# A change to a kernel

A Trainium2 kernel in raw Bass. Each change is traced through the code before it is run; then its result is given, and at the end why.

## The inputs

The reference program's inputs, by name, type and shape:

~~~text
x: float32 [50000, 128]
src: int32 [25000]
dst: int32 [25000]
L0_gnn_W1: float32 [128, 256]
L0_gnn_b1: float32 [256]
L0_gnn_W2: float32 [256, 128]
L0_gnn_b2: float32 [128]
L1_gnn_W_msg: float32 [128, 128]
L1_gnn_b_msg: float32 [128]
L1_gnn_W_att: float32 [256, 1]
L1_gnn_b_att: float32 [1]
L1_gnn_W_ih: float32 [384, 128]
L1_gnn_b_ih: float32 [384]
L1_gnn_W_hh: float32 [384, 128]
L1_gnn_b_hh: float32 [384]
L1_gnn_gamma: float32 [128]
L1_gnn_beta: float32 [128]
~~~

## The kernel

This version passes the check below. Parts that the changes do not touch are left out, as marked.

~~~python
from contextlib import ExitStack
import concourse.bass as bass
import numpy as np
from concourse import mybir
N = 50000
E = 25000
D = 128
P = 128
J = 4
GN = J * P
NG = -(-N // GN)
NP = NG * GN
NT = NG * J
TAIL = N - (NG - 1) * GN
U = 4
KEPT = 54
FREE = NG - KEPT
HS = 7
HU = 2 * HS
ET = -(-E // P)
EP = ET * P
EL = EP + P
QC = 4
QT = NT // QC
DM = D + 2
PAD_DST = 65535
SKIP = 1 << 20
SURE = 1e30
LN_EPS = 1e-5
BN_EPS = 1e-5
ALU = mybir.AluOpType
ACT = mybir.ActivationFunctionType
AX_X = mybir.AxisListType.X
F32 = mybir.dt.float32
I32 = mybir.dt.int32
F16 = mybir.dt.float16
BF16 = mybir.dt.bfloat16
class Group:
    def __init__(self, i, c, kept=None):
        self.i, self.c = i, c
        self.index = i * U + c
        self.fixed = isinstance(i, int)
        self.kept = self.index >= FREE if self.fixed else kept
    def slot(self, k):
        return self.c % k
    def done(self):
        return self.i * U + (self.c + 1)
    def freed(self, k):
        return self.i * U + (self.c + 1 - k)
    def dma(self, k, n=1):
        return self.i * (16 * n * (U // k)) + 16 * n * (self.c // k + 1)
    def dma_freed(self, k, n=1):
        return self.i * (16 * n * (U // k)) + 16 * n * (self.c // k)
def groups_of_slot(u, k):
    return len(range(u, NG, k))
def wait_all_dmas(eng, slots, n=1, groups=NG):
    for u, sem in enumerate(slots):
        eng.wait_ge(sem, 16 * n * len(range(u, groups, len(slots))))
def wait(eng, sem, value):
    if isinstance(value, int) and value <= 0:
        return
    eng.wait_ge(sem, value)
def in_register(eng, value):
    return value if isinstance(value, int) else eng.to_reg(value)
def run_pass(eng, step, lag, kept_only=False):
    def at(i, u, kept=None):
        def group_of(stage_lag):
            g = Group(i, u - stage_lag, kept)
            return None if g.fixed and not (FREE if kept_only else 0) <= g.index < NG else g
        return group_of
    first, border, last = -(-(lag + U) // U), FREE // U, NG // U
    if not kept_only:
        for t in range(first * U):
            step(at(t // U, t % U))
        with eng.Fori(first, border) as i:
            for u in range(U):
                step(at(i, u, False))
    for t in range(border * U, (border + first) * U):
        step(at(t // U, t % U))
    with eng.Fori(border + first, last) as i:
        for u in range(U):
            step(at(i, u, True))
    for t in range(last * U, NG + lag):
        step(at(t // U, t % U))
def build_gnn(nc, x, src, dst, w1, b1, w2, b2, wmsg, bmsg, watt, batt, wih, bih, whh, bhh, gamma, beta, out):
    ctx = ExitStack()
    with ctx:
        def sb(name, shape, dt=F32):
            return ctx.enter_context(nc.sbuf_tensor(name, shape, dt))
        def sem(name):
            return ctx.enter_context(nc.semaphore(name))
        def sems(name, k):
            return [sem(f"{name}{u}") for u in range(k)]
        XP = nc.dram_tensor("XP", [NG, P, J * D], F32).ap()
        G2 = nc.dram_tensor("G2", [NG, P, J * D], F32).ap()
        MT = nc.dram_tensor("MT", [NG, P, J * DM], F32).ap()
        SUM = nc.dram_tensor("SUM", [NG, P, J * D], F32).ap()
        SUMM = nc.dram_tensor("SUMM", [NG, P, J * DM], F32).ap()
        OWN = nc.dram_tensor("OWN", [NG, P, J * D], F32).ap()
        YT = nc.dram_tensor("YT", [NG, P, GN], F32).ap()
        HT = nc.dram_tensor("HT", [NG, P, GN], F32).ap()
        AD = nc.dram_tensor("AD", [NG, P, J], F32).ap()
        xp_rows = XP.rearrange("g p (j d) -> (g p j) d", d=D)
        g2_rows = G2.rearrange("g p (j d) -> (g p j) d", d=D)
        mt_rows = MT.rearrange("g p (j d) -> (g p j) d", d=DM)
        sum_rows = SUM.rearrange("g p (j d) -> (g p j) d", d=D)
        summ_rows = SUMM.rearrange("g p (j d) -> (g p j) d", d=DM)
        def group_of_table(table, g):
            return table[bass.ds(g.index, 1)].rearrange("a p n -> (a p) n")
        bank = [ctx.enter_context(nc.psum_tensor(f"bank{b}", [P, 512], F32)) for b in range(8)]
        bank_r, bank_n = (bank[2], bank[6]), (bank[5], bank[7])
        ident = sb("ident", [P, P])
        ones = sb("ones", [P, P])
        scale_diag = sb("scale_diag", [P, P])
        before = sb("before", [P, P])
        after = sb("after", [P, P])
        col_n = sb("col_n", [P, P])
        part_n = sb("part_n", [P, 1])
        tile_h = sb("tile_h", [P, NT], F16)
        tile_base = sb("tile_base", [P, NT])
        sum_row = sb("sum_row", [P, NT])
        w1_sb = sb("w1_sb", [P, 2 * P])
        w2_sb = sb("w2_sb", [P, 2, D])
        wm_sb = sb("wm_sb", [P, DM])
        wih_sb = sb("wih_sb", [P, 3 * D])
        whh_sb = sb("whh_sb", [P, 3 * D])
        b1_sb = sb("b1_sb", [P, 2])
        bih_sb = sb("bih_sb", [P, 3])
        bhh_sb = sb("bhh_sb", [P, 3])
        brz_sb = sb("brz_sb", [P, 2])
        gb_sb = sb("gb_sb", [P, 2])
        batt_sb = sb("batt_sb", [P, 1])
        b2_row = sb("b2_row", [P, D])
        bm_row = sb("bm_row", [P, DM])
        eps_sb = sb("eps_sb", [P, 2])
        ROWI = sb("ROWI", [P, NT], I32)
        LOC = sb("LOC", [P, NT])
        DINV = sb("DINV", [P, NT])
        slow = sb("slow", [P, 1])
        fast = sb("fast", [P, 1])
        slow_i = sb("slow_i", [P, 1], I32)
        def several(name, n, shape, dt=F32):
            return [sb(f"{name}{u}", shape, dt) for u in range(n)]
        zeros = sb("zeros", [P, J * DM])
        e_src = sb("e_src", [P, ET], I32)
        e_dst = sb("e_dst", [P, ET], I32)
# ... lines 147 to 160 left out
        def two(name, shape, dt=F32):
            return [sb(f"{name}{u}", shape, dt) for u in range(2)]
# ... lines 163 to 165 left out
        loc_g = several("loc_g", 2, [P, J])
        la = several("la", 2, [P, J])
        lg = several("lg", 2, [P, J])
        att = several("att", 2, [P, J])
        ad_out = several("ad_out", 4, [P, J])
        st6 = several("st6", 4, [P, J, 6])
        st_s = several("st_s", 4, [P, J])
        st_d = several("st_d", 4, [P, J])
        st_v = several("st_v", 4, [P, J])
        st_q = several("st_q", 4, [P, J])
        st_r = several("st_r", 4, [P, J])
        st_m = several("st_m", 4, [P, J])
        hsum = sb("hsum", [P, NG])
        hsq = sb("hsq", [P, NG])
        bn = sb("bn", [P, 8])
        gath = several("gath", 4, [P, J, DM])
        onehot = several("onehot", 2, [P, J, P])
        keep = sb("keep", [P, KEPT * GN])
        def kept(g, at=0, n=GN):
            return keep[:, bass.ds((g.index - FREE) * GN + at, n)]
        first_steps = ExitStack()
        def early(name, shape, dt=F32):
            return first_steps.enter_context(nc.sbuf_tensor(name, shape, dt))
        dst_e = early("dst_e", [P, ET], I32)
        src_e = early("src_e", [P, ET], I32)
        hi_i = early("hi_i", [P, ET], I32)
        lo_i = early("lo_i", [P, ET], I32)
        hi_f = early("hi_f", [P, ET])
        lo_f = early("lo_f", [P, ET])
        oh_hi = early("oh_hi", [P, HS, NT], BF16)
        oh_lo = early("oh_lo", [P, HS, P], BF16)
        cnt = early("cnt", [P, NT])
        deg = early("deg", [P, NT])
        root = early("root", [P, NT])
        t_a = early("t_a", [P, NT])
        t_b = early("t_b", [P, NT])
        tile_cnt = early("tile_cnt", [P, QC])
        start_i = early("start_i", [P, QC], I32)
        win_src = early("win_src", [P, QC, P], I32)
        win_dst = early("win_dst", [P, QC, P], I32)
        win_t = early("win_t", [P, QC, P], I32)
        win_u = early("win_u", [P, QC, P], I32)
        win_sf = early("win_sf", [P, QC, P])
        win_df = early("win_df", [P, QC, P])
        held = early("held", [P, 1])
        first_steps.close()
        pages = several("page", 28, [P, J * DM])[::-1]
        def names(*counts):
            left = iter(pages)
            return [[next(left)[:, 0:GN] for _ in range(n)] for n in counts]
        s_x, s_o = names(4, 4)
        a_x, a_xb, a_v, a_s, a_T, a_h0, a_h1, a_g, a_r = names(4, 4, 2, 2, 2, 2, 2, 4, 4)
        n_r, n_z, n_y, n_T = names(4, 4, 4, 4)
        n_m = pages[16:20]
        c_y, c_ad, c_h, c_a, c_r, c_z, c_u, c_n, c_t, c_d, c_e, c_sq, c_junk = names(4, 4, 4, 2, 2, 2, 2, 2, 1, 1, 2, 1, 1)
        o_h, o_y, o_t, o_o = names(4, 4, 4, 4)
        loaded = sem("loaded")
        w_loaded = sem("w_loaded")
        consts = sem("consts")
        zeroed = sem("zeroed")
        oh_ready = sem("oh_ready")
        oh_used = sem("oh_used")
        deg_plus = sem("deg_plus")
        rooted = sem("rooted")
        cnt_copied = sem("cnt_copied")
        tile_cnts = sem("tile_cnts")
        tile_cnts_sb = sem("tile_cnts_sb")
        starts = sem("starts")
        starts_sb = sem("starts_sb")
        windows = sem("windows")
        windows_f = sem("windows_f")
        windows_T = sem("windows_T")
        held_rows = sem("held_rows")
# ... lines 239 to 242 left out
        def gathered(n, g):
            return g.dma(4, J) + 16 * J * n * groups_of_slot(g.slot(4), 4)
# ... lines 245 to 261 left out
        W_LOADS = 15
        CONSTS = 9
        CLEARS = 1
        def general_clear(sp, n, table, width):
            flag = sp.value_load(slow_i[0:1, 0:1], min_val=0, max_val=1)
            with sp.If(flag > 0):
                with sp.Fori(0, NG) as g:
                    sp.dma_start(table[bass.ds(g, 1)].rearrange("a p n -> (a p) n"), zeros[:, 0:J * width])\
                      .then_inc(gen["clear"], 16)
        def general_pool(pool, n, rows, sums, width):
            q = gen
            flag = pool.value_load(slow_i[0:1, 0:1], min_val=0, max_val=1)
            with pool.If(flag > 0):
                pool.wait_ge(q["clear"], 16 * NG * (n + 1))
                last_row = pool.to_reg(NP - 1)
                with pool.Fori(0, ET) as t:
                    tiles = in_register(pool, t + (n * ET + 1))
                    pool.wait_ge(ready, 1)
                    pool.wait_ge(q["idx"], tiles)
                    pool.indirect_dma_start(e_msg[:, 0:width], None, rows, bass.IndirectOffsetOnAxis(ap=one_src[:, 0:1], axis=0),
                                            bounds_check=last_row, oob_is_err=False).then_inc(q["rows"], 16)
                    pool.indirect_dma_start(e_sum[:, 0:width], None, sums, bass.IndirectOffsetOnAxis(ap=one_tab[:, 0:1], axis=0),
                                            bounds_check=last_row, oob_is_err=False).then_inc(q["rows2"], 16)
                    if n == 2:
                        pool.indirect_dma_start(e_tgt[:, 0:width], None, rows, bass.IndirectOffsetOnAxis(ap=one_tab[:, 0:1], axis=0),
                                                bounds_check=last_row, oob_is_err=False).then_inc(q["attd"], 16)
                    pool.wait_ge(ready, 1)
                    pool.wait_ge(q["new"], tiles)
                    pool.indirect_dma_start(sums, bass.IndirectOffsetOnAxis(ap=one_out[:, 0:1], axis=0), e_new[:, 0:width], None,
                                            bounds_check=last_row, oob_is_err=False).then_inc(q["out"], 16)
                pool.wait_ge(q["out"], 16 * ET * (n + 1))
        def general_act(act, n):
            flag = act.value_load(slow_i[0:1, 0:1], min_val=0, max_val=1)
            with act.If(flag > 0):
                q = gen
                with act.Fori(0, ET) as t:
                    act.wait_ge(q["msg"], t + 1)
                    nc.scalar.activation(e_att[:, 1:2], e_att[:, 0:1], ACT.Sigmoid, bias=batt_sb[:, 0:1]).then_inc(q["att"], 1)
        def general_tensor(pe, n, width):
            flag = pe.value_load(slow_i[0:1, 0:1], min_val=0, max_val=1)
            q = gen
            with pe.If(flag > 0):
                with pe.Fori(0, ET) as t:
                    pe.wait_ge(q["idx"], t + (n * ET + 1))
                    nc.tensor.transpose(bank[5][:, 0:P], e_col[:], ident[:]).then_inc(q["colT"], 1)
                    pe.wait_ge(q["same"], t + (n * ET + 1))
                    nc.tensor.matmul(bank[6][:, 0:width], e_same[:], e_msg[:, 0:width], start=True, stop=True).then_inc(q["prod"], 1)
        def general_vector(dve, n, width, link):
            flag = dve.value_load(slow_i[0:1, 0:1], min_val=0, max_val=1)
            q = gen
            with dve.If(flag > 0):
                with dve.Fori(0, ET) as t:
                    nc.vector.tensor_copy(one_src[:], e_src[:, bass.ds(t, 1)])
                    nc.vector.tensor_copy(one_tab[:], e_dst[:, bass.ds(t, 1)])
                    nc.vector.tensor_copy(one_f[:, 0:1], e_dstf[:, bass.ds(t, 1)])
                    nc.vector.tensor_scalar(e_col[:], ones[:], e_dstf[:, bass.ds(t, 1)], None, ALU.mult).then_inc(q["idx"], 1)
                    dve.wait_ge(q["colT"], t + (n * ET + 1))
                    dve.wait_ge(q["idx"], t + (n * ET + 1))
                    nc.vector.tensor_scalar(e_same[:], bank[5][:, 0:P], one_f[:, 0:1], None, ALU.is_equal).then_inc(q["place"], 1)
                    dve.wait_ge(q["place"], t * 3 + (3 * n * ET + 1))
                    nc.vector.tensor_tensor_reduce(e_junk[:], e_same[:], after[:], 1.0, 0.0, ALU.mult, ALU.add, one_f[:, 1:2])\
# ... lines 323 to 328 left out
                    if n == 2:
# ... lines 330 to 332 left out
                        dve.wait_ge(q["att"], t + 1)
                        nc.vector.tensor_scalar(e_msg[:, 0:width], e_msg[:, 0:width], e_att[:, 1:2], None, ALU.mult).then_inc(q["same"], 1)
                    else:
                        dve.wait_ge(q["place"], t * 3 + (3 * n * ET + 3))
# ... lines 337 to 346 left out
        def _(sp):
# ... lines 348 to 361 left out
            with sp.Fori(0, KEPT) as i:
                sp.dma_start(keep[:, bass.ds(i * GN, GN)], x[bass.ds(i + FREE, 1)].rearrange("a p n -> (a p) n")).then_inc(kept_in, 16)
            def scale(group_of):
                if (g := group_of(0)) and not g.kept:
                    k = g.slot(4)
                    wait(sp, s_done, g.freed(4))
                    sp.dma_start(s_x[k], group_of_table(x, g)).then_inc(s_in[k], 16)
                if g := group_of(3):
                    k = g.slot(4)
                    done, half = in_register(sp, g.done()), in_register(sp, g.done() - FREE)
                    wait(sp, s_done, done)
                    if g.kept:
                        wait(sp, s_half, half)
                    sp.dma_start(group_of_table(XP, g), s_o[k]).then_inc(s_st[k], 16)
# ... lines 376 to 379 left out
            def conv(group_of):
                if (g := group_of(0)) and not g.kept:
                    k = g.slot(4)
                    wait(sp, a_xbs, g.freed(4))
                    sp.dma_start(a_x[k], group_of_table(x, g)).then_inc(a_in[k], 16)
                if g := group_of(6):
                    k = g.slot(4)
                    wait(sp, a_gs, g.done())
                    sp.dma_start(group_of_table(G2, g), a_g[k]).then_inc(a_st[k], 16)
                    wait(sp, a_rs, g.done())
                    sp.dma_start(group_of_table(OWN, g), a_r[k]).then_inc(a_st[k], 16)
# ... lines 391 to 409 left out
            def gru(group_of):
                if g := group_of(0):
                    k = g.slot(4)
                    wait(sp, c_las, g.freed(4))
                    sp.dma_start(c_ad[k], AD[bass.ds(g.index, 1)].rearrange("a p j -> a (p j)").to_broadcast([P, GN]))\
                      .then_inc(c_ina[k], 16)
                if g := group_of(2):
# ... lines 417 to 419 left out
                    sp.dma_start(c_y[k], group_of_table(YT, g)).then_inc(c_iny[k], 16)
                if (g := group_of(7)) and not g.kept:
                    k = g.slot(4)
                    wait(sp, c_hh, g.done())
                    sp.dma_start(group_of_table(HT, g), c_h[k]).then_inc(c_st[k], 16)
            run_pass(sp, gru, 7)
            wait_all_dmas(sp, c_st, 1, FREE)
            sp.wait_ge(c_sqs, NG)
            def final(group_of):
                if g := group_of(0):
                    k = g.slot(4)
                    if not g.kept:
                        wait(sp, o_tr, g.freed(4))
                        sp.dma_start(o_h[k], group_of_table(HT, g)).then_inc(o_inh[k], 16)
                    wait(sp, o_q, g.freed(4))
                    if g.kept:
                        wait(sp, o_tr, g.freed(4))
                    sp.dma_start(o_y[k], group_of_table(YT, g)).then_inc(o_iny[k], 16)
                if g := group_of(7):
                    k = g.slot(4)
                    wait(sp, o_oo, g.done())
                    sp.dma_start(group_of_table(out, g), o_o[k]).then_inc(o_st[k], 16)
            run_pass(sp, final, 7)
            wait_all_dmas(sp, o_st)
        @block.gpsimd
        def _(pool):
            exact = dict(allow_small_or_imprecise_dtypes=True)
            nc.gpsimd.iota(tile_h[:], [[1, NT]], base=0, channel_multiplier=0, **exact).then_inc(consts, 1)
            nc.gpsimd.iota(col_n[:], [[1, P]], base=0, channel_multiplier=0, **exact).then_inc(consts, 1)
            nc.gpsimd.iota(part_n[:], [[0, 1]], base=0, channel_multiplier=1, **exact).then_inc(consts, 1)
            nc.gpsimd.iota(tile_base[:], [[P, NT]], base=0, channel_multiplier=0, **exact).then_inc(consts, 1)
            nc.gpsimd.iota(sum_row[:], [[GN, NG], [1, J]], base=0, channel_multiplier=J, **exact).then_inc(consts, 1)
            nc.gpsimd.memset(ones[:], 1.0).then_inc(consts, 1)
            pool.wait_ge(consts, 6)
            for m, op, base, step in ((ident, ALU.is_equal, 0, -1), (before, ALU.is_gt, 0, 1)):
                nc.gpsimd.affine_select(out=m[:], in_=ones[:], compare_op=op, fill=0.0, base=base,
                                        pattern=[[step, P]], channel_multiplier=-step).then_inc(consts, 1)
            nc.gpsimd.affine_select(out=after[:], in_=ones[:], compare_op=ALU.is_gt, fill=0.0, base=0,
                                    pattern=[[-1, P]], channel_multiplier=1).then_inc(consts, 1)
            pool.wait_ge(starts_sb, 1)
            for arr, win in ((src, win_src), (dst, win_dst)):
                flat = arr.rearrange("(a b) -> a b", b=1)
                for c in range(QC):
                    nc.gpsimd.indirect_dma_start(win[0:QT, c, :], None, flat,
                                                 bass.IndirectOffsetOnAxis(ap=start_i[0:QT, c:c + 1], axis=0)).then_inc(windows, 16)
            def gathers(n, table, sum_table, width, used_rows):
                last_row = pool.to_reg(NP - 1)
                def step(group_of, rows):
                    g = group_of(0)
                    k = g.slot(4)
                    pair = rowi[k // 2]
                    copied = in_register(pool, g.i * (U // 2) + (g.c // 2 + 1) + n * (NG // 2))
                    used = in_register(pool, g.freed(4))
                    if k % 2 == 0:
                        reads = in_register(pool, gathered(n, g) - 16 * J)
# ... lines 475 to 477 left out
                        wait(pool, landed[k + 1], reads2)
                        nc.gpsimd.tensor_copy(pair[:], ROWI[:, bass.ds(g.index * J, 2 * J)]).then_inc(idx, 1)
                    pool.wait_ge(ready, 1)
                    if k % 2 == 0:
                        wait(pool, idx, copied)
                    wait(pool, used_rows, used)
                    for j in range(J):
                        nc.gpsimd.indirect_dma_start(gath[k][:, j, 0:width], None, rows,
                                                     bass.IndirectOffsetOnAxis(ap=pair[:, k % 2 * J + j:k % 2 * J + j + 1], axis=0),
                                                     bounds_check=last_row, oob_is_err=False).then_inc(landed[k], 16)
                flag = pool.value_load(slow_i[0:1, 0:1], min_val=0, max_val=1)
                with pool.If(flag < 1):
                    run_pass(pool, lambda group_of: step(group_of, table), 0)
                with pool.If(flag > 0):
                    run_pass(pool, lambda group_of: step(group_of, sum_table), 0)
                for u in range(4):
# ... lines 494 to 507 left out
        def _(act):
# ... lines 509 to 513 left out
            def scale(group_of):
                if g := group_of(0):
                    k = g.slot(4)
                    wait(act, s_done, g.freed(4))
                    if g.kept:
                        wait(act, s_half, g.freed(4) - FREE)
                    nc.scalar.activation(scl[k][:], DINV[:, bass.ds(g.index * J, J)], ACT.Copy).then_inc(s_dd, 1)
                    if not g.kept:
                        wait(act, s_in[k], g.dma(4))
# ... lines 523 to 579 left out
            def gru(group_of):
# ... lines 581 to 613 left out
                if g := group_of(5):
                    k = g.slot(4)
                    wait(act, c_hh, g.done())
                    wait(act, c_sqs, g.done() - 1)
                    n = TAIL if g.fixed and g.index == NG - 1 else GN
                    nc.scalar.activation(c_sq[0][:, 0:n], kept(g, 0, n) if g.kept else c_h[k], ACT.Square,
                                         accum_out=hsq[:, bass.ds(g.index, 1)]).then_inc(c_sqs, 1)
            act.wait_ge(bn_ok, 1)
            run_pass(act, gru, 5)
# ... lines 623 to 626 left out
            def final(group_of):
                if g := group_of(3):
                    k = g.slot(4)
                    wait(act, o_var, g.done())
                    nc.scalar.activation(st_q[k][:], st_v[k][:], ACT.Sqrt, bias=eps_sb[:, 0:1], scale=1.0 / D).then_inc(o_root, 1)
                if g := group_of(4):
                    k = g.slot(4)
                    wait(act, o_rs, g.done())
                    wait(act, o_st[k], g.dma_freed(4))
                    for j in range(J):
                        last = nc.scalar.activation(o_o[k][:, j * D:(j + 1) * D], bank[k][:, j * D:(j + 1) * D], ACT.Identity,
                                                    bias=st_m[k][:, j:j + 1], scale=st_r[k][:, j:j + 1])
                    last.then_inc(o_oo, 1)
            run_pass(act, final, 4)
        @block.vector
        def _(dve):
            count = [0]
            def link(ins):
                count[0] += 1
                ins.then_inc(dchain, 1)
                dve.wait_ge(dchain, count[0])
            nc.vector.memset(bm_row[:, D:DM], 0.0).then_inc(zeroed, 1)
            nc.vector.memset(eps_sb[:, 0:1], LN_EPS)
            link(nc.vector.memset(eps_sb[:, 1:2], BN_EPS))
            dve.wait_ge(loaded, 32)
            nc.vector.tensor_scalar(hi_i[:], dst_e[:], 7, None, ALU.logical_shift_right)
            link(nc.vector.tensor_scalar(lo_i[:], dst_e[:], P - 1, None, ALU.bitwise_and))
            nc.vector.tensor_copy(hi_f[:], hi_i[:])
            link(nc.vector.tensor_copy(lo_f[:], lo_i[:]))
            dve.wait_ge(consts, CONSTS)
            def one_hots(i):
                for c in range(HU):
                    if c % 2 == 0:
                        wait(dve, oh_used, i * HU + (c + 2 - HS))
                    s = c % HS
                    nc.vector.tensor_scalar(oh_hi[:, s, :], tile_h[:], hi_f[:, bass.ds(i * HU + c, 1)], None, ALU.is_equal)
                    nc.vector.tensor_scalar(oh_lo[:, s, :], tile_h[:, 0:P], lo_f[:, bass.ds(i * HU + c, 1)], None, ALU.is_equal)\
                      .then_inc(oh_ready, 1)
            one_hots(0)
            with dve.Fori(1, ET // HU) as i:
                one_hots(i)
            dve.wait_ge(oh_used, ET)
            nc.vector.tensor_scalar(deg[:], bank[0][:, 0:NT], 1.0, None, ALU.add).then_inc(deg_plus, 1)
            nc.vector.tensor_copy(cnt[:], bank[0][:, 0:NT]).then_inc(cnt_copied, 1)
            dve.wait_ge(rooted, 1)
            dve.wait_ge(deg_plus, 1)
            link(nc.vector.reciprocal(DINV[:], root[:]))
            link(nc.vector.tensor_tensor(t_a[:], DINV[:], DINV[:], ALU.mult))
            link(nc.vector.tensor_tensor(t_b[:], t_a[:], deg[:], ALU.mult))
            link(nc.vector.tensor_scalar(t_a[:], t_b[:], -0.5, 1.5, ALU.mult, ALU.add))
            nc.vector.tensor_tensor(DINV[:], DINV[:], t_a[:], ALU.mult).then_inc(dinv_ready, 1)
            dve.wait_ge(tile_cnts, 1)
            nc.vector.tensor_copy(tile_cnt[0:QT, :], bank[1][0:QT, 0:QC]).then_inc(tile_cnts_sb, 1)
            dve.wait_ge(starts, 1)
            nc.vector.tensor_copy(start_i[0:QT, :], bank[2][0:QT, 0:QC]).then_inc(starts_sb, 1)
            dve.wait_ge(windows, 16 * 2 * QC)
            q = slice(0, QT)
            def table_row(to, of, tmp):
                link(nc.vector.tensor_scalar(to, of, P - 1, 2, ALU.bitwise_and, ALU.logical_shift_left))
                link(nc.vector.tensor_scalar(tmp, of, 7, J - 1, ALU.logical_shift_right, ALU.bitwise_and))
                link(nc.vector.tensor_tensor(to, to, tmp, ALU.bitwise_or))
                link(nc.vector.tensor_scalar(tmp, of, 9, 9, ALU.logical_shift_right, ALU.logical_shift_left))
                link(nc.vector.tensor_tensor(to, to, tmp, ALU.bitwise_or))
            table_row(win_t[q], win_src[q], win_u[q])
            nc.vector.tensor_copy(win_sf[q], win_t[q])
            nc.vector.tensor_copy(win_df[q], win_dst[q]).then_inc(windows_f, 1)
            dve.wait_ge(windows_T, 1)
            link(nc.vector.tensor_tensor(LOC[:], bank[4][:, 0:NT], tile_base[:], ALU.subtract))
            link(nc.vector.tensor_scalar(t_a[:], LOC[:], 0.0, None, ALU.is_ge))
            link(nc.vector.scalar_tensor_tensor(t_b[:], LOC[:], float(P), t_a[:], ALU.is_lt, ALU.mult))
            nc.vector.tensor_reduce(held[:], t_b[:], AX_X, ALU.add).then_inc(held_rows, 1)
            link(nc.vector.scalar_tensor_tensor(t_a[:], t_b[:], -float(SKIP), bank[3][:, 0:NT], ALU.mult, ALU.add))
            link(nc.vector.tensor_scalar(t_a[:], t_a[:], float(SKIP), None, ALU.add))
            dve.wait_ge(held_sum, 1)
            nc.vector.tensor_scalar(slow[:], bank[5][:, 0:1], float(E), None, ALU.not_equal)
            nc.vector.tensor_scalar(slow_i[:], bank[5][:, 0:1], float(E), None, ALU.not_equal)
            link(nc.vector.tensor_scalar(fast[:], bank[5][:, 0:1], float(E), None, ALU.is_equal))
            link(nc.vector.tensor_scalar(t_b[:], sum_row[:], slow[:, 0:1], None, ALU.mult))
            link(nc.vector.scalar_tensor_tensor(ROWI[:], t_a[:], fast[:, 0:1], t_b[:], ALU.mult, ALU.add))
            link(nc.vector.tensor_scalar(held[:], part_n[:], slow[:, 0:1], None, ALU.mult))
            link(nc.vector.tensor_scalar(LOC[:], LOC[:], fast[:, 0:1], held[:, 0:1], ALU.mult, ALU.add))
            dve.wait_ge(w_loaded, 16 * W_LOADS)
            nc.vector.tensor_tensor(brz_sb[:], bih_sb[:, 0:2], bhh_sb[:, 0:2], ALU.add).then_inc(bn_ok, 1)
            table_row(e_src[:], src_e[:], hi_i[:])
            table_row(e_dst[:], dst_e[:], hi_i[:])
            nc.vector.tensor_copy(e_rowf[:], e_dst[:])
            link(nc.vector.tensor_copy(e_dstf[:], dst_e[:]))
# ... lines 714 to 716 left out
            def scale(group_of):
                if g := group_of(0):
                    k = g.slot(4)
                    wait(dve, s_dd, g.done())
                    wait(dve, s_st[k], g.dma_freed(4))
                    for j in range(3):
                        last = nc.vector.tensor_scalar(s_o[k][:, j * D:(j + 1) * D], kept(g, j * D, D),
                                                       scl[k][:, j:j + 1], None, ALU.mult)
                    last.then_inc(s_half, 1)
            dve.wait_ge(kept_in, 16 * KEPT)
            run_pass(dve, scale, 0, kept_only=True)
            general_vector(dve, 0, D, link)
            wait_all_dmas(dve, s_st)
            tile_of_slot = col_n[:].unsqueeze(1).to_broadcast([P, J, P])
            row_b2 = b2_row[:].unsqueeze(1).to_broadcast([P, J, D])
            def by_tile(rows):
                return rows.rearrange("p (j d) -> p j d", j=J)
            def one_hot(g, used, made):
                wait(dve, used, g.freed(2))
                nc.vector.tensor_tensor(onehot[g.slot(2)][:], tile_of_slot,
                                        LOC[:, bass.ds(g.index * J, J)].unsqueeze(2).to_broadcast([P, J, P]),
                                        ALU.is_equal).then_inc(made, 1)
            def conv(group_of):
                if g := group_of(0):
                    one_hot(g, a_agg, a_oh)
                if g := group_of(1):
                    k = g.slot(4)
                    wait(dve, a_scaled, g.freed(4))
                    nc.vector.tensor_copy(scl[k][:], DINV[:, bass.ds(g.index * J, J)]).then_inc(s_dd, 1)
                    if not g.kept:
                        wait(dve, a_in[k], g.dma(4))
# ... lines 748 to 756 left out
                if g := group_of(5):
                    k = g.slot(4)
                    nc.vector.tensor_copy(scl2[k][:], DINV[:, bass.ds(g.index * J, J)]).then_inc(n_dd, 1)
                    wait(dve, a_out, g.done())
                    wait(dve, a_st[k], g.dma_freed(4, 2))
# ... lines 762 to 779 left out
            def norm(group_of):
# ... lines 781 to 791 left out
                if g := group_of(0):
                    one_hot(g, n_agg, n_oh)
                    k = g.slot(4)
                    wait(dve, n_zz, g.freed(4))
                    nc.vector.tensor_copy(scl2[k][:], DINV[:, bass.ds(g.index * J, J)]).then_inc(n_dd, 1)
                if g := group_of(6):
                    k = g.slot(4)
# ... lines 799 to 815 left out
            def row_stats(g, rows_of, s6, used):
                k = g.slot(4)
                wait(dve, used, g.freed(4))
                for j in range(J):
                    last = nc.vector.bn_stats(st6[k][:, j, :], rows_of(j))
                last.then_inc(s6, 1)
# ... lines 822 to 847 left out
            def gru(group_of):
                if g := group_of(1):
                    one_hot(g, c_agg, c_oh)
                if g := group_of(0):
                    k = g.slot(2)
                    wait(dve, c_las, g.freed(2))
                    nc.vector.tensor_copy(loc_g[k][:], LOC[:, bass.ds(g.index * J, J)]).then_inc(c_dd, 1)
                if g := group_of(3):
                    k = g.slot(2)
# ... lines 857 to 862 left out
                if g := group_of(0):
# ... lines 864 to 868 left out
                    for j in range(J):
                        last = nc.vector.scalar_tensor_tensor(c_junk[0][:, j * P:(j + 1) * P], col_n[:], loc_g[k][:, j:j + 1],
                                                              by_row[:, :, j:j + 1].rearrange("p n a -> p (n a)"), ALU.is_equal, ALU.mult,
                                                              accum_out=la[k][:, j:j + 1])
                    last.then_inc(c_las, 1)
# ... lines 874 to 891 left out
                if g := group_of(4):
# ... lines 893 to 897 left out
                    if not g.kept:
                        wait(dve, c_st[g.slot(4)], g.dma_freed(4))
                        wait(dve, c_sqs, g.freed(4))
                    n = TAIL if g.fixed and g.index == NG - 1 else GN
                    if n < GN:
                        nc.vector.tensor_tensor(kept(g, n, GN - n), c_e[k][:, n:GN], c_n[k][:, n:GN], ALU.add)
                    h = kept(g, 0, n) if g.kept else c_h[g.slot(4)]
                    nc.vector.scalar_tensor_tensor(h, c_e[k][:, 0:n], 1.0, c_n[k][:, 0:n], ALU.mult, ALU.add,
                                                   accum_out=hsum[:, bass.ds(g.index, 1)]).then_inc(c_hh, 1)
            run_pass(dve, gru, 4)
            dve.wait_ge(c_sqs, NG)
            dve.wait_ge(c_hh, NG)
            nc.vector.tensor_reduce(bn[:, 0:1], hsum[:], AX_X, ALU.add)
            link(nc.vector.tensor_reduce(bn[:, 1:2], hsq[:], AX_X, ALU.add))
            link(nc.vector.tensor_scalar(bn[:, 0:1], bn[:, 0:1], 1.0 / N, None, ALU.mult))
            link(nc.vector.tensor_tensor(bn[:, 4:5], bn[:, 0:1], bn[:, 0:1], ALU.mult))
            link(nc.vector.scalar_tensor_tensor(bn[:, 4:5], bn[:, 1:2], 1.0 / N, bn[:, 4:5], ALU.mult, ALU.subtract))
            nc.vector.tensor_scalar(bn[:, 2:3], bn[:, 4:5], 0.0, None, ALU.max).then_inc(bn_v, 1)
            dve.wait_ge(bn_r, 1)
            link(nc.vector.reciprocal(bn[:, 4:5], bn[:, 3:4]))
            link(nc.vector.tensor_tensor(bn[:, 5:6], gb_sb[:, 0:1], bn[:, 4:5], ALU.mult))
            link(nc.vector.tensor_tensor(bn[:, 7:8], bn[:, 5:6], bn[:, 0:1], ALU.mult))
            link(nc.vector.tensor_tensor(bn[:, 6:7], gb_sb[:, 1:2], bn[:, 7:8], ALU.subtract))
            nc.vector.tensor_scalar(scale_diag[:], ident[:], bn[:, 5:6], None, ALU.mult).then_inc(bn_ok, 1)
            wait_all_dmas(dve, c_st, 1, FREE)
            def final(group_of):
                if g := group_of(2):
                    k = g.slot(4)
                    wait(dve, o_tr, g.done())
                    row_stats(g, lambda j: bank[k][:, j * D:(j + 1) * D], o_s6, o_oo)
                normaliser(group_of(2), group_of(3), o_s6, o_sd, o_root, o_dq, o_var, o_rs)
                if g := group_of(0):
                    k = g.slot(4)
                    wait(dve, o_tr, g.freed(4))
                    if g.kept:
                        nc.vector.tensor_scalar(o_t[k], kept(g), bn[:, 5:6], bn[:, 6:7], ALU.mult, ALU.add).then_inc(o_q, 1)
                    else:
                        wait(dve, o_iny[k], g.dma(4))
                        nc.vector.tensor_scalar(o_t[k], o_y[k], bn[:, 6:7], None, ALU.add).then_inc(o_q, 1)
            run_pass(dve, final, 3)
        @block.tensor
        def _(pe):
            def count_edges(i, first, last):
                for c in range(HU):
                    pe.wait_ge(oh_ready, i * HU + (c + 1))
                    nc.tensor.matmul(bank[0][:, 0:NT], oh_lo[:, c % HS, :], oh_hi[:, c % HS, :], start=first and c == 0,
                                     stop=last and c == HU - 1, skip_group_check=True).then_inc(oh_used, 1)
            count_edges(0, True, False)
            with pe.Fori(1, ET // HU - 1) as i:
                count_edges(i, False, False)
            count_edges(ET // HU - 1, False, True)
            pe.wait_ge(consts, CONSTS)
            pe.wait_ge(cnt_copied, 1)
            for c in range(QC):
                last = nc.tensor.matmul(bank[1][0:QT, c:c + 1], cnt[:, c * QT:(c + 1) * QT], ones[:, 0:1], start=True, stop=True)
            last.then_inc(tile_cnts, 1)
            pe.wait_ge(tile_cnts_sb, 1)
            for c in range(QC):
                for b in range(c):
                    nc.tensor.matmul(bank[2][0:QT, c:c + 1], ones[0:QT, 0:QT], tile_cnt[0:QT, b:b + 1], start=(b == 0), stop=False)
                last = nc.tensor.matmul(bank[2][0:QT, c:c + 1], before[0:QT, 0:QT], tile_cnt[0:QT, c:c + 1], start=(c == 0), stop=True)
            last.then_inc(starts, 1)
            pe.wait_ge(windows_f, 1)
            for win, b in ((win_sf, 3), (win_df, 4)):
                for c in range(QC):
                    last = nc.tensor.transpose(bank[b][:, c * QT:(c + 1) * QT], win[0:QT, c, :], ident[0:QT, 0:QT])
            last.then_inc(windows_T, 1)
            pe.wait_ge(held_rows, 1)
            nc.tensor.matmul(bank[5][:, 0:1], ones[:], held[:], start=True, stop=True).then_inc(held_sum, 1)
            pe.wait_ge(w_loaded, 16 * W_LOADS)
            pe.wait_ge(ready, 1)
            general_tensor(pe, 0, D)
            def sums(n, g, made, agg):
                k = g.slot(2)
                wait(pe, made, g.done())
                wait(pe, landed[g.slot(4)], gathered(n, g))
                for j in range(J):
                    last = nc.tensor.matmul(bank[k][:, j * D:(j + 1) * D], onehot[k][:, j, :], gath[g.slot(4)][:, j, 0:D],
                                            start=True, stop=True)
                last.then_inc(agg, 1)
            def conv(group_of):
# ... lines 979 to 981 left out
                if g := group_of(2):
                    wait(pe, a_scaled, g.done())
                    wait(pe, a_trc, g.done() - 1)
                    for j in range(J):
                        last = nc.tensor.transpose(bank[2][:, j * P:(j + 1) * P], a_s[g.slot(2)][:, j * D:(j + 1) * D], ident[:])
                    last.then_inc(a_tr, 1)
                if g := group_of(3):
                    wait(pe, a_trc, g.done())
                    wait(pe, a_relu, g.done() - 1)
                    for h in range(2):
                        last = nc.tensor.matmul(bank[3 + h][:], w1_sb[:, h * P:(h + 1) * P], a_T[g.slot(2)], start=True, stop=True)
                    last.then_inc(a_hid, 1)
                if g := group_of(4):
# ... lines 995 to 997 left out
                    for j in range(J):
                        for h, rows in enumerate((a_h0, a_h1)):
                            last = nc.tensor.matmul(bank[5 + k][:, j * D:(j + 1) * D], rows[k][:, j * P:(j + 1) * P],
                                                    w2_sb[:, h, :], start=(h == 0), stop=(h == 1))
                    last.then_inc(a_out, 1)
# ... lines 1003 to 1005 left out
            def norm(group_of):
# ... lines 1007 to 1009 left out
                if g := group_of(3):
# ... lines 1011 to 1013 left out
                    for j in range(J):
                        last = nc.tensor.transpose(bank[2 + k][:, j * P:(j + 1) * P], n_y[g.slot(4)][:, j * D:(j + 1) * D], ident[:])
                    last.then_inc(n_tr, 1)
                if g := group_of(5):
                    wait(pe, n_trc, g.done())
                    if g.kept:
                        wait(pe, n_hk, g.freed(2) - FREE)
                        nc.tensor.matmul(bank[6 + g.slot(2)][:], whh_sb[:, 2 * D:3 * D], n_T[g.slot(4)],
                                         start=True, stop=True).then_inc(n_hn, 1)
                    wait(pe, n_mc, g.done() - 1)
                    for j in range(J):
# ... lines 1025 to 1031 left out
            def gru(group_of):
                if g := group_of(3):
# ... lines 1034 to 1038 left out
                    wait(pe, c_aT, g.done())
                    nc.tensor.matmul(bank_r[k][:], wih_sb[:, 0:D], a, start=False, stop=True).then_inc(c_pr, 1)
                    if not g.kept:
                        wait(pe, c_t1, g.done() - 1)
                        nc.tensor.matmul(bank[4][:], whh_sb[:, 2 * D:3 * D], y, start=True, stop=True).then_inc(c_ph, 1)
                    wait(pe, c_t2, g.freed(2))
                    nc.tensor.matmul(bank_n[k][:], wih_sb[:, 2 * D:3 * D], a, start=True, stop=True).then_inc(c_pi, 1)
                    wait(pe, c_zs, g.done() - 1)
                    nc.tensor.matmul(bank[3][:], whh_sb[:, D:2 * D], y, start=True, stop=False)
                    nc.tensor.matmul(bank[3][:], wih_sb[:, D:2 * D], a, start=False, stop=True).then_inc(c_pz, 1)
                if g := group_of(1):
                    k = g.slot(2)
# ... lines 1051 to 1076 left out
_INS = ["x", "src", "dst", "W1", "b1", "W2", "b2", "W_msg", "b_msg", "W_att", "b_att", "W_ih", "b_ih", "W_hh", "b_hh", "gamma", "beta"]
def kernel(**inputs):
# ... lines 1079 to 1086 left out
    def columns(v):
        return np.ascontiguousarray(v.reshape(-1, P).T)
# ... lines 1089 to 1096 left out
    args = [nc.dram_tensor(f"in_{k}", arrays[k].shape, mybir.dt.from_np(arrays[k].dtype), kind="ExternalInput").ap() for k in _INS]
    result = nc.dram_tensor("out_y", [NG, P, J * D], F32, kind="ExternalOutput").ap()
# ... lines 1099 to 1103 left out
~~~

## The check

Each version is built for the chip and then run in the instruction-level simulator with its race detector on. The run must end, and the outputs must be finite and agree with the reference within bounds. A version can fail by a data race, a semaphore race, a deadlock, NaN or inf, wrong values, a read of memory that it has not written, or a refusal by the build. The simulator fills memory that was never written with NaN and refuses most reads of bytes that still belong to an earlier tile.

## Change 1, to the kernel above

~~~diff
--- before.py
+++ after.py
@@ -15,9 +15,11 @@
 U = 4
 KEPT = 54
 FREE = NG - KEPT
-HS = 7
-HU = 2 * HS
+HB = 8
+HS = 3
 ET = -(-E // P)
+HN = -(-ET // HB)
+NO_TILE = 511
 EP = ET * P
 EL = EP + P
 QC = 4
@@ -116,7 +118,6 @@
         after = sb("after", [P, P])
         col_n = sb("col_n", [P, P])
         part_n = sb("part_n", [P, 1])
-        tile_h = sb("tile_h", [P, NT], F16)
         tile_base = sb("tile_base", [P, NT])
         sum_row = sb("sum_row", [P, NT])
         w1_sb = sb("w1_sb", [P, 2 * P])
@@ -190,10 +191,11 @@
         src_e = early("src_e", [P, ET], I32)
         hi_i = early("hi_i", [P, ET], I32)
         lo_i = early("lo_i", [P, ET], I32)
-        hi_f = early("hi_f", [P, ET])
-        lo_f = early("lo_f", [P, ET])
-        oh_hi = early("oh_hi", [P, HS, NT], BF16)
-        oh_lo = early("oh_lo", [P, HS, P], BF16)
+        hi_f = early("hi_f", [P, HN, HB], F16)
+        lo_f = early("lo_f", [P, HN, HB], F16)
+        col_h = early("col_h", [P, NT, HB], F16)
+        oh_hi = early("oh_hi", [P, HS, NT, HB], BF16)
+        oh_lo = early("oh_lo", [P, HS, P, HB], BF16)
         cnt = early("cnt", [P, NT])
         deg = early("deg", [P, NT])
         root = early("root", [P, NT])
@@ -444,7 +446,7 @@
         @block.gpsimd
         def _(pool):
             exact = dict(allow_small_or_imprecise_dtypes=True)
-            nc.gpsimd.iota(tile_h[:], [[1, NT]], base=0, channel_multiplier=0, **exact).then_inc(consts, 1)
+            nc.gpsimd.iota(col_h[:], [[1, NT], [0, HB]], base=0, channel_multiplier=0, **exact).then_inc(consts, 1)
             nc.gpsimd.iota(col_n[:], [[1, P]], base=0, channel_multiplier=0, **exact).then_inc(consts, 1)
             nc.gpsimd.iota(part_n[:], [[0, 1]], base=0, channel_multiplier=1, **exact).then_inc(consts, 1)
             nc.gpsimd.iota(tile_base[:], [[P, NT]], base=0, channel_multiplier=0, **exact).then_inc(consts, 1)
@@ -651,21 +653,18 @@
             dve.wait_ge(loaded, 32)
             nc.vector.tensor_scalar(hi_i[:], dst_e[:], 7, None, ALU.logical_shift_right)
             link(nc.vector.tensor_scalar(lo_i[:], dst_e[:], P - 1, None, ALU.bitwise_and))
-            nc.vector.tensor_copy(hi_f[:], hi_i[:])
-            link(nc.vector.tensor_copy(lo_f[:], lo_i[:]))
+            link(nc.vector.memset(hi_f[:, HN - 1, :], NO_TILE))
+            link(nc.vector.memset(lo_f[:, HN - 1, :], 0.0))
+            nc.vector.tensor_copy(hi_f[:].rearrange("p n b -> p (n b)")[:, 0:ET], hi_i[:])
+            link(nc.vector.tensor_copy(lo_f[:].rearrange("p n b -> p (n b)")[:, 0:ET], lo_i[:]))
             dve.wait_ge(consts, CONSTS)
-            def one_hots(i):
-                for c in range(HU):
-                    if c % 2 == 0:
-                        wait(dve, oh_used, i * HU + (c + 2 - HS))
-                    s = c % HS
-                    nc.vector.tensor_scalar(oh_hi[:, s, :], tile_h[:], hi_f[:, bass.ds(i * HU + c, 1)], None, ALU.is_equal)
-                    nc.vector.tensor_scalar(oh_lo[:, s, :], tile_h[:, 0:P], lo_f[:, bass.ds(i * HU + c, 1)], None, ALU.is_equal)\
-                      .then_inc(oh_ready, 1)
-            one_hots(0)
-            with dve.Fori(1, ET // HU) as i:
-                one_hots(i)
-            dve.wait_ge(oh_used, ET)
+            for n in range(HN):
+                slot = n % HS
+                wait(dve, oh_used, n + 1 - HS)
+                nc.vector.tensor_tensor(oh_lo[:, slot], col_h[:, 0:P, :], lo_f[:, n:n + 1, :].to_broadcast([P, P, HB]), ALU.is_equal)
+                nc.vector.tensor_tensor(oh_hi[:, slot], col_h[:], hi_f[:, n:n + 1, :].to_broadcast([P, NT, HB]), ALU.is_equal)\
+                  .then_inc(oh_ready, 1)
+            dve.wait_ge(oh_used, HN)
             nc.vector.tensor_scalar(deg[:], bank[0][:, 0:NT], 1.0, None, ALU.add).then_inc(deg_plus, 1)
             nc.vector.tensor_copy(cnt[:], bank[0][:, 0:NT]).then_inc(cnt_copied, 1)
             dve.wait_ge(rooted, 1)
@@ -937,15 +936,13 @@
             run_pass(dve, final, 3)
         @block.tensor
         def _(pe):
-            def count_edges(i, first, last):
-                for c in range(HU):
-                    pe.wait_ge(oh_ready, i * HU + (c + 1))
-                    nc.tensor.matmul(bank[0][:, 0:NT], oh_lo[:, c % HS, :], oh_hi[:, c % HS, :], start=first and c == 0,
-                                     stop=last and c == HU - 1, skip_group_check=True).then_inc(oh_used, 1)
-            count_edges(0, True, False)
-            with pe.Fori(1, ET // HU - 1) as i:
-                count_edges(i, False, False)
-            count_edges(ET // HU - 1, False, True)
+            for n in range(HN):
+                slot = n % HS
+                pe.wait_ge(oh_ready, n + 1)
+                for c in range(HB):
+                    last = nc.tensor.matmul(bank[0][:, 0:NT], oh_lo[:, slot, :, c], oh_hi[:, slot, :, c],
+                                            start=n == 0 and c == 0, stop=n == HN - 1 and c == HB - 1, skip_group_check=True)
+                last.then_inc(oh_used, 1)
             pe.wait_ge(consts, CONSTS)
             pe.wait_ge(cnt_copied, 1)
             for c in range(QC):
~~~

### Trace

1. The diff in order.
 - Constants: `HS` goes from 7 to 3. `HB = 8`, `HN` and `NO_TILE = 511` are new, and `HU` goes.
 - `tile_h` (784 bytes, permanent) goes.
 - Early buffers: `hi_f`/`lo_f` become F16 `[P, HN, HB]`, `col_h` is new, and `oh_hi`/`oh_lo` gain an inner `HB`.
 - Pool: the first iota writes `col_h`, still with one `consts` increment.
 - Vector: two linked memsets are added, then copies into flattened views, then 25 batches of two `tensor_tensor`. The final wait becomes `oh_used >= HN`.
 - Tensor: 25 batches of 8 matmuls into bank 0, with one `oh_used` increment per batch.

2. Numbers: ET = ceil(25000/128) = 196, HN = ceil(196/8) = 25, so there are 200 columns. NG = 98, NT = 392, FREE = 44.

3. Padding. The last batch holds columns 192..199, and the copies fill 0..195. The memset writes all of 192..199 first, under `link`, so the copy comes after it. Columns 196..199 keep hi = 511, which no tile number 0..391 equals, so they add zero. `PAD_DST = 65535` also shifts to 511. F16 holds every integer up to 2048 exactly. This closes.

4. Is `hi_i` complete before its copy? The `link` on `lo_i` is behind it on Vector's FIFO queue and is waited for. The last `link` on `lo_f` likewise follows the `hi_f` copy. `col_h` is covered by `dve.wait_ge(consts, CONSTS)`: six increments before the affine_selects and three after make 9, unchanged.

5. The ring. n = 0, 1, 2: the wait value is at most 0 and is skipped. n = 3: slot 0, `oh_used >= 1`, so batch 0 has been read. n = 12: slot 0, `oh_used >= 10`, so batch 9 has been read. n = 24: slot 0, `oh_used >= 22`, so batch 21 is done. Tensor waits for `oh_ready >= n + 1`, raised by the second write of the pair, with the first ahead of it in the same queue. Its increment sits on the eighth matmul, and matmuls complete in program order. No cycle: batch 3 needs only batch 0.

6. PSUM. Only n = 0, c = 0 has `start`, and 392 fp32 fit bank 0. All later matmuls accumulate. Vector reads bank 0 after `oh_used >= 25`, which Tensor reaches exactly.

7. Operands. `oh_lo[:, slot, :, c]` is 128 partitions by 128 elements at step 8, and `oh_hi[:, slot, :, c]` is 392 elements at step 8. Both stay inside the partition row and take partitions from dim 0. Both are BF16, and 392 is below 512. The broadcast `[P, 1, 8]` to `[P, 392, 8]` is a step of 0 in a source. Products of 0 and 1 accumulate exactly in fp32.

8. Space. In bytes per partition the early buffers are now:
 - `dst_e`, `src_e`, `hi_i`, `lo_i`: 3136, up to 3136.
 - `hi_f`, `lo_f`: 800, up to 3936.
 - `col_h`: 392·8·2 = 6272, up to 10208.
 - `oh_hi`: 3·392·8·2 = 18816, up to 29024.
 - `oh_lo`: 6144, up to 35168.
 - `cnt`, `deg`, `root`, `t_a`, `t_b`: 7840, up to 43008.
 - `tile_cnt`, `start_i`: 32, up to 43040.
 - six `win_*`: 12288, up to 55328.
 - `held`: 4, up to 55332.

 The 28 pages need 28·2080 = 58240. The early set is still smaller than the pages and the permanent part shrank by 784, so the build has room.

9. Fitting is not the whole question, as `first_steps.close()` puts the pages on the same bytes. Which pages are used first? The list is reversed by `[::-1]`, so `s_x` takes pages 27, 26, 25, 24 and `s_o` takes 23, 22, 21, 20. Page 20 starts at 41600 under ascending allocation. The old early set was 3136 + 1568 + 5488 + 1792 + 7840 + 32 + 12288 + 4 = 32148 bytes, wholly below 41600. So the scale pass shared no byte with the first steps.

10. Now it does. `s_x[1]` (54080..56128) lies on `win_df` (53280..55328) and `held`. `s_x[2]` (52000..54048) lies on `win_sf` and `win_df`. `s_x[3]` (49920..51968) lies on `win_u` and `win_sf`. `s_o[0]` (47840) lies on `win_t` and `win_u`, `s_o[1]` on `win_dst` and `win_t`, `s_o[2]` on `win_src` and `win_dst`. `s_o[3]` (41600..43648) lies on `t_b`, `tile_cnt`, `start_i` and `win_src`. A few alignment bytes do not change this.

11. Does a wait order the scale pass after those buffers? The SP load is `wait(sp, s_done, g.freed(4))`, then the DMA into `s_x[k]`. For groups 0..3 freed is -3..0, so no wait is issued. The loads of `keep` just before carry no visible wait either. On ACT, the visible scale lines wait for `s_done`, `s_in` and, only for kept groups, `s_half`. `DINV` is ready with `dinv_ready`, before `starts` and `windows`. The split, with Vector scaling part of the kept groups only after its first steps, fits ACT beginning while Vector still prepares the windows.

12. Consequence: the SP queue can fill `s_x[1..3]` while Vector counts edges. Later Vector writes `win_sf`/`win_df` there and Tensor transposes them, while ACT reads `s_x[k]`. ACT writes to `s_o` can also meet the indirect DMAs into `win_src`/`win_dst`. Nothing printed orders these pairs. Lines 348 to 361 and 509 to 513 are left out and could hold a wait, so this rests on the printed ones.

13. Low pages: `e_dst` is computed from `dst_e` at offset 0, on page 0, which scale does not use. `hi_i` is similar. This place adds nothing.

14. Weighing: the counting, ring, padding, PSUM and operands hold. The early set grew by 23184 bytes and crossed 41600, under the pages that the scale pass uses first. The forecast is a data race between the `s_x`/`s_o` accesses and the window buffers. Wrong values could follow, but the detector would meet the unordered accesses first. An unseen wait before the scale pass is the remaining chance of a pass.

Verdict before the run: it fails with a data race (chance of passing: 14 in 100).

### Result

The version read memory that it had not written, or went out of bounds.

~~~text
RuntimeError: Attempt to read data for sbuf tensor start_i (id: 127) accessed memory that's potentially conflicting with
  - page20 (line 91, 
~~~

## Trying a fix

Steps 10 to 12 found it: `start_i` (43024..43040) lies inside the message's `page20`, which is `s_o[3]`; the message is cut there. The repair must put every buffer live after counting below 41600. Sharing the one-hot bytes does that and keeps `HB` and `HS`.

~~~diff
--- before.py
+++ after.py
@@ -195,6 +195,8 @@
         lo_f = early("lo_f", [P, HN, HB], F16)
         col_h = early("col_h", [P, NT, HB], F16)
-        oh_hi = early("oh_hi", [P, HS, NT, HB], BF16)
-        oh_lo = early("oh_lo", [P, HS, P, HB], BF16)
+        counting = ExitStack()
+        oh_hi = counting.enter_context(nc.sbuf_tensor("oh_hi", [P, HS, NT, HB], BF16))
+        oh_lo = counting.enter_context(nc.sbuf_tensor("oh_lo", [P, HS, P, HB], BF16))
+        counting.close()
         cnt = early("cnt", [P, NT])
         deg = early("deg", [P, NT])
~~~

The one-hots span 10208..35168. The buffers from `cnt` to `held` need 20164 bytes and now end near 30372, so both stay below 41600. The new overlap is ordered: `cnt` and `deg` are written after `oh_used` reaches `HN`, and the rest follows from them. The one-hot tail reaches page 16, which scale does not use. Left-out waits and a fault hidden behind the early stop remain as risks, smaller than the case for a pass. Chance of passing: 87 in 100.

The patched version passed the check.

The pass confirms the placement: after the one-hots are dead, their bytes serve `cnt` to `held`, and scale's pages stay clear. It cures the fault and keeps `HB` and `HS`, with no wait added and no visible overlap given up. "every buffer live after counting" asks too much: `deg` is last read before `dinv_ready`, so it may lie under `s_o`, if Scalar waits for `dinv_ready` in its left-out lines before it scales. A wait that orders the scale pass after the last use would also do. The order of `root` rests on left-out Scalar lines. The patched version was not run on a chip.

## Why change 1 failed

Closing a scope frees addresses but orders nothing: `first_steps.close()` stands before `pages`, so only waits, explicit drains or disjoint bytes keep the two sets apart. The scale pass needs `DINV`, ready at `dinv_ready`, before the window offsets are even written. Before the change the early set ended at 32148, below 41600. A chip could be harmed too: overwritten offsets would fetch wrong edge windows, and the engines run unsynchronized. That no wait in lines 348 to 361 and 509 to 513 holds the scale pass back is inferred from the refusal, as those lines are not printed.

The trace in hindsight. Step 14 went wrong: "the detector would meet the unordered accesses first". The order in which the checks fire was assumed. Step 10 had already placed `start_i` under `s_o[3]`, and the check states that most reads of bytes that still belong to another (earlier) tile are refused, so a read through the old name after the bytes change owner can draw that refusal.

Step 12 then followed only the `win_*` buffers. It dropped `start_i`, although `wait_ge(starts_sb, 1)` and the `indirect_dma_start` that reads it are printed and come before any window is filled.

The layout figures recount correctly: 32148 bytes before, 55332 after, growth 23184. The second overlap that the trace named, `s_x` and `s_o` over the window buffers, is absent from the patched version, where `win_df` ends at 30368. No run tested that overlap alone.

To carry over. When buffers of a closed scope grow and later buffers reuse their bytes, lay out both sets in bytes and, for each overlap, look for a wait that orders the last early access, read or write, before the first later write. If the old name can be read after the new owner has written, count the ownership refusal among the possible results beside a data race.
